# A change to a kernel

A Trainium2 kernel in Tile for eight cores. Each change is traced through the code before it is run; then its result is given, and at the end why.

## The inputs

From the reference program:

~~~python
kernel_name = 'mk_decoder_postln_d1_seqx_r4_93de76'
~~~

The reference program's inputs, by name, type and shape, before any split over the cores:

~~~text
x: bfloat16 [8, 256, 512]
ctx_2048: bfloat16 [8, 256, 512]
L0_attn_Wq: bfloat16 [512, 512]
L0_attn_Wk: bfloat16 [512, 512]
L0_attn_Wv: bfloat16 [512, 512]
L0_attn_Wo: bfloat16 [512, 512]
L0_attn_Wdown: bfloat16 [32, 32]
L0_attn_Wup: bfloat16 [32, 32]
L0_xattn_decay: bfloat16 [1, 16, 1]
L0_ffn_gate_cp: bfloat16 [8134]
L0_ffn_up_cp: bfloat16 [8134]
L0_ffn_down_cp: bfloat16 [8134]
~~~

## The kernel

This version passes the check below.

~~~python
import numpy as np
import ml_dtypes
import concourse.bass as bass
from concourse import mybir
BF = mybir.dt.bfloat16
F32 = mybir.dt.float32
AF = mybir.ActivationFunctionType
OP = mybir.AluOpType
AX = mybir.AxisListType
GROUPS = [list(range(8))]
NC_PTS = 8134
N_W = 1 << 20
STEP = (NC_PTS - 1) / (N_W - 1)
EPS = 1e-5
SC = 2.0 ** -30
RCLAMP = 1e24 * SC
VMAX = float(np.finfo(np.float32).max) / 512 * SC * SC
PAD = 2 + 3 * NC_PTS + 16
def input_shard_spec():
    return {
        "x": (("core_a", "core_b", "hbm"), None, None),
        "ctx_2048": (("core_a", "core_b", "hbm"), None, None),
        "L0_attn_Wq": (("core_a", "core_b"), "hbm"),
        "L0_attn_Wk": (("core_a", "core_b"), "hbm"),
        "L0_attn_Wv": (("core_a", "core_b"), "hbm"),
        "L0_attn_Wo": (("core_a", "core_b"), "hbm"),
    }
def _catmull(f):
    return np.stack([
        0.5 * (-f + 2 * f * f - f ** 3),
        0.5 * (2 - 5 * f * f + 3 * f ** 3),
        0.5 * (f + 4 * f * f - 3 * f ** 3),
        0.5 * (-f * f + f ** 3),
    ])
def _base(r):
    return 1016 * r + (5 * r) // 8 - 2
def _spline_tables():
    p = np.arange(128.0)
    s = (p - 63.5) / 64
    basis = np.stack([s ** 0, s, 2 * s ** 2 - 1, 4 * s ** 3 - 3 * s])
    pinv = np.linalg.pinv(basis.T)
    q = np.arange(8192)
    t0 = 128 * q * STEP
    i0 = np.minimum(np.floor(t0).astype(int), NC_PTS - 2)
    d = t0 - i0
    u = d[None, :] + STEP * p[:, None]
    c0 = np.einsum("kp,jpq->jkq", pinv, _catmull(u))
    c1 = np.einsum("kp,jpq->jkq", pinv, _catmull(u - 1))
    seg0 = np.zeros((5, 4, 8192))
    seg1 = np.zeros((5, 4, 8192))
    seg0[:4] = c0
    seg1[1:] = c1
    high = u >= 1
    first = (d + STEP * 64 < 1) | (i0 >= NC_PTS - 2)
    high[:, i0 >= NC_PTS - 2] = False
    a = np.where(first, seg0, seg1)
    b = np.where(first, seg1 - seg0, seg0 - seg1)
    mask = np.where(first[None], high, ~high)
    table = np.zeros((8, 2, 2, 4, 8, 512), np.float32)
    for r in range(8):
        for half in range(2):
            qq = 1024 * r + 512 * half + np.arange(512)
            t = np.arange(512)
            start = _base(r) + 127 * (4 * half + t // 128) + t % 128
            for o in range(5):
                c = i0[qq] - 1 + o
                live = (np.abs(a[o][:, qq]).sum(0) + np.abs(b[o][:, qq]).sum(0)) > 0
                c = np.clip(c, 0, NC_PTS - 1)
                j = c - start
                assert np.all((j[live] >= 0) & (j[live] < 8)), (r, half, o)
                for kind, co in ((0, a), (1, b)):
                    for k in range(4):
                        tt = t[live]
                        np.add.at(table[r, half, kind, k], (j[live], tt), co[o, k, qq][live])
    table = table.reshape(8, 128, 512)
    lhs = np.zeros((2, 2, 4, 8, 128), np.float32)
    lhs[:] = basis[None, None, :, None, :]
    lhs = lhs.reshape(128, 128).astype(ml_dtypes.bfloat16)
    mask = mask.astype(np.float32).reshape(128, 8, 1024).transpose(1, 0, 2)
    return table.astype(ml_dtypes.bfloat16), lhs, np.ascontiguousarray(mask).astype(np.uint8)
def kernel(tc, ins, outs):
    nc = tc.nc
    PE, DVE, ACT, POOL, SP = nc.tensor, nc.vector, nc.scalar, nc.gpsimd, nc.sync
    x_d = ins["x"]
    ctx_d = ins["ctx_2048"]
    out = outs[0]
    table, basis, mask = _spline_tables()
    bf = ml_dtypes.bfloat16
    tab_d = nc.inline_tensor(table, name="spl_table")
    mask_d = nc.inline_tensor(mask, name="spl_mask")
    cst = np.zeros((128, 136), np.float32)
    cst[:, :128] = np.eye(128)
    cst[:, 128:132] = np.kron(np.eye(4), np.ones((32, 1)))
    cst_d = nc.inline_tensor(cst.astype(bf), name="consts")
    bas = np.zeros((128, 320), np.float32)
    bas[:, :128] = basis.astype(np.float32)
    bas[:8, 128:192] = np.tile(np.eye(8), (1, 8))
    bas[:4, 192:320] = np.kron(np.eye(4), np.ones((1, 32)))
    bas_d = nc.inline_tensor(bas.astype(bf), name="spl_basis")
    pad_d = nc.dram_tensor("cp_pad", [PAD], BF)
    scale = float(1.0 / np.sqrt(32.0))
    from contextlib import ExitStack
    with ExitStack() as top:
        sb = top.enter_context(tc.tile_pool(name="sb", bufs=1))
        psS = top.enter_context(tc.tile_pool(name="psS", bufs=3, space=bass.MemoryType.PSUM))
        psA = top.enter_context(tc.tile_pool(name="psA", bufs=2, space=bass.MemoryType.PSUM))
        def bank(shape, dt=F32):
            return psA.tile(shape, dt, name="a", tag="a")
        def two_banks(shape):
            return psS.tile(shape, F32, name="s", tag="s")
        def evac(eng, o, i):
            if eng is ACT:
                ACT.copy(out=o, in_=i)
            else:
                eng.tensor_copy(out=o, in_=i)
        allQK = sb.tile([128, 8, 2, 2, 128], BF, name="allQK")
        allVO = sb.tile([128, 8, 2, 2, 128], BF, name="allVO")
        allGU = sb.tile([128, 8, 2, 1024], BF, name="allGU")
        allD = sb.tile([128, 8, 1024], BF, name="allD")
        every = [sb.tile([128, 8, 512], BF, name=f"every{t}") for t in range(2)]
        cc = top.enter_context(tc.collective(
            replica_groups=GROUPS, sems=6,
            shared_outs=[allQK[:], allVO[:], allGU[:], allD[:], every[0][:], every[1][:]]))
        wqk = sb.tile([128, 2, 256], BF, name="wqk")
        wvo = sb.tile([128, 2, 256], BF, name="wvo")
        c_sb = sb.tile([128, 136], BF, name="c_sb")
        wds = sb.tile([128, 32], BF, name="wds")
        wus = sb.tile([128, 32], BF, name="wus")
        x_sb = sb.tile([128, 2, 512], BF, name="x_sb")
        ctx_sb = sb.tile([128, 2, 512], BF, name="ctx_sb")
        b_sb = sb.tile([128, 320], BF, name="b_sb")
        spl_l = b_sb[:, 0:128]
        dec = sb.tile([4, 4], BF, name="dec")
        cps = [ins[n] for n in ("L0_ffn_gate_cp", "L0_ffn_up_cp", "L0_ffn_down_cp")]
        ident = c_sb[:, 0:128]
        def stacked(w):
            return bass.AP(w.tensor, w.offset, [[0, 4], [32, 32], [1, 32]])
        wd_d, wu_d = ins["L0_attn_Wdown"], ins["L0_attn_Wup"]
        SP.dma_start(out=wqk[:, 0], in_=ins["L0_attn_Wq"][:, :])
        ACT.dma_start(out=c_sb[:], in_=cst_d[:])
        SP.dma_start(out=wqk[:, 1], in_=ins["L0_attn_Wk"][:, :])
        ACT.dma_start(out=wds[:], in_=stacked(wd_d[:, :]))
        SP.dma_start(out=pad_d[2:2 + NC_PTS], in_=cps[0][:])
        ACT.dma_start(out=pad_d[2 + NC_PTS:2 + 2 * NC_PTS], in_=cps[1][:])
        SP.dma_start(out=wvo[:, 0], in_=ins["L0_attn_Wv"][:, :])
        ACT.dma_start(out=wvo[:, 1], in_=ins["L0_attn_Wo"][:, :])
        SP.dma_start(out=pad_d[2 + 2 * NC_PTS:2 + 3 * NC_PTS], in_=cps[2][:])
        ACT.dma_start(out=wus[:], in_=stacked(wu_d[:, :]))
        SP.dma_start(out=x_sb[:], in_=x_d[0].rearrange("(t p) d -> p t d", p=128))
        ACT.dma_start(out=b_sb[:], in_=bas_d[:])
        with nc.allow_non_contiguous_dma(reason="16 elements"):
            ACT.dma_start(out=dec[:], in_=ins["L0_xattn_decay"].rearrange("a (c h) b -> h (a c b)", h=4))
        SP.dma_start(out=ctx_sb[:], in_=ctx_d[0].rearrange("(t p) d -> p t d", p=128))
        POOL.dma_start(out=pad_d[0:2], in_=cps[0][0:2])
        POOL.dma_start(out=pad_d[2 + 3 * NC_PTS:], in_=cps[0][0:PAD - 2 - 3 * NC_PTS])
        pid = POOL.partition_id()
        tab = sb.tile([128, 512], BF, name="tab")
        POOL.dma_start(out=tab[:], in_=tab_d[bass.ds(pid, 1), :, :].rearrange("a p t -> (a p) t"))
        msk = sb.tile([128, 1024], mybir.dt.uint8, name="msk")
        POOL.dma_start(out=msk[:], in_=mask_d[bass.ds(pid, 1), :, :].rearrange("a p t -> (a p) t"))
        base = pid * 1016 + (pid * 5) // 8
        cpw = sb.tile([8, 3, 1024], BF, name="cpw")
        for m in range(3):
            src0 = pad_d[bass.ds(base + m * NC_PTS, 1)]
            POOL.dma_start(
                out=cpw[:, m, :].rearrange("j (b s) -> j b s", b=8),
                in_=bass.AP(src0.tensor, src0.offset, [[1, 8], [127, 8], [1, 128]]))
        mhalf = sb.tile([128, 1], F32, name="mhalf")
        DVE.memset(mhalf[:], -0.5)
        ones = sb.tile([128, 128], BF, name="ones")
        DVE.memset(ones[:], 1.0)
        negm = sb.tile([128, 2, 4, 128], BF, name="negm")
        DVE.memset(negm[:], 0.0)
        v_aug = sb.tile([128, 2, 16, 33], BF, name="v_aug")
        DVE.memset(v_aug[:, :, :, 32:33], 1.0)
        def block_diag(src, name):
            o = sb.tile([128, 128], BF, name=name)
            DVE.tensor_tensor(out=o[:].rearrange("p (b r) -> p b r", b=4),
                              in0=src[:].rearrange("p (o r) -> p o r", o=1).to_broadcast([128, 4, 32]),
                              in1=c_sb[:, 128:132].rearrange("p (b o) -> p b o", o=1).to_broadcast([128, 4, 32]), op=OP.mult)
            return o
        def fold(w, rhs, dst, eng):
            pw = bank([128, 2, 2, 128])
            for c in range(2):
                for i in range(2):
                    PE.matmul(pw[:, c, i], lhsT=w[:, i, 128 * c:128 * c + 128], rhs=rhs[i], start=True, stop=True)
            evac(eng, dst[:], pw[:])
        bdq = block_diag(wds, "bdq")
        mineQK = sb.tile([128, 2, 2, 128], BF, name="mineQK")
        fold(wqk, (bdq[:], bdq[:]), mineQK, DVE)
        cc.remote_dma_broadcast_einops(allQK[:], mineQK[:], remote_sem=cc.sems[0], repeat="R p c i o -> S p R c i o")
        cc.wait_inc(cc.sems[0], 16, acquire=[allQK[:]])
        bdu = block_diag(wus, "bdu")
        bdv = sb.tile([128, 128], BF, name="bdv")
        bdqT = sb.tile([128, 128], BF, name="bdqT")
        pt = bank([128, 128], BF)
        PE.transpose(pt[:], bdq[:], ident)
        ACT.copy(out=bdqT[:], in_=pt[:])
        pt = bank([128, 128])
        PE.matmul(pt[:], lhsT=bdqT[:], rhs=bdu[:], start=True, stop=True)
        ACT.copy(out=bdv[:], in_=pt[:])
        mineVO = sb.tile([128, 2, 2, 128], BF, name="mineVO")
        fold(wvo, (bdv[:], ident), mineVO, ACT)
        cc.remote_dma_broadcast_einops(allVO[:], mineVO[:], remote_sem=cc.sems[1], repeat="R p c i o -> S p R c i o")
        cc.wait_inc(cc.sems[1], 16, acquire=[allVO[:]])
        def across(W, c, i):
            return W[:].rearrange("p (oc h) c i o -> p oc h c i o", h=2)[:, :, c // 2, c % 2, i]
        mineW = sb.tile([128, 3, 1024], BF, name="mineW")
        rep = b_sb[0:8, 128:192]
        def spline(m):
            prod = sb.tile([128, 512], BF, name="prod", bufs=2)
            pr = bank([128, 512])
            for h in range(2):
                PE.matmul(pr[64 * h:64 * h + 64], lhsT=rep, rhs=cpw[:, m, 512 * h:512 * h + 512], start=True, stop=True,
                          tile_position=(0, 64 * h), skip_group_check=True)
            DVE.tensor_tensor(out=prod[:], in0=pr[:], in1=tab[:], op=OP.mult)
            A = two_banks([128, 2, 512])
            B = two_banks([128, 2, 512])
            for half in range(2):
                for kind, T in ((0, A), (1, B)):
                    lo = 64 * half + 32 * kind
                    PE.matmul(T[:, half], lhsT=spl_l[lo:lo + 32, :], rhs=prod[lo:lo + 32, :],
                              start=True, stop=(kind == 1))
            tmp = sb.tile([128, 2, 512], BF, name="spl_tmp", bufs=2)
            DVE.tensor_tensor(out=tmp[:], in0=B[:], in1=msk[:].rearrange("p (h t) -> p h t", h=2), op=OP.mult)
            for half in range(2):
                PE.matmul(A[:, half], lhsT=ident, rhs=tmp[:, half], start=False, stop=True)
            fl = A[:].rearrange("p h t -> p (h t)")
            w = 4 if m < 2 else 16
            ACT.copy(out=mineW[:, m].rearrange("p (c i) -> p c i", c=w),
                     in_=fl.rearrange("p (i c) -> p c i", c=w))
        def transposed(src):
            pt = bank([128, 4, 256], BF)
            for t in range(2):
                for c in range(4):
                    PE.transpose(pt[:, c, 128 * t:128 * t + 128], src[:, t, 128 * c:128 * c + 128], ident)
            return pt
        xT = sb.tile([128, 4, 256], BF, name="xT")
        pt = transposed(x_sb)
        DVE.tensor_copy(out=xT[:, 0:2], in_=pt[:, 0:2])
        ACT.copy(out=xT[:, 2:4], in_=pt[:, 2:4])
        for m in range(2):
            spline(m)
        cc.remote_dma_broadcast_einops(allGU[:], mineW[:, 0:2], remote_sem=cc.sems[2], repeat="R p m f -> S p R m f")
        cc.wait_inc(cc.sems[2], 16, acquire=[allGU[:]])
        kv = sb.tile([128, 4, 256], F32, name="kv")
        rT = sb.tile([128, 4, 256], BF, name="rT")
        rC = sb.tile([128, 4, 256], BF, name="rC")
        r1 = sb.tile([128, 2, 512], F32, name="r1")
        decf = sb.tile([128, 4], F32, name="decf")
        def scan_in():
            pt = transposed(ctx_sb)
            ACT.activation(out=kv[:], in_=pt[:], func=AF.Square, scale=float(np.sqrt(SC)))
            pdec = bank([128, 4])
            PE.matmul(pdec[:], lhsT=b_sb[0:4, 192:320], rhs=dec[:], start=True, stop=True)
            DVE.tensor_copy(out=decf[:], in_=pdec[:])
        def scan(c):
            DVE.tensor_tensor_scan(out=rT[:, c], data0=decf[:, c:c + 1].to_broadcast([128, 256]), data1=kv[:, c], initial=0.0,
                                   op0=OP.mult, op1=OP.add)
        def scan_out():
            DVE.tensor_scalar(out=rC[:], in0=rT[:], scalar1=-RCLAMP, scalar2=RCLAMP, op0=OP.max, op1=OP.min)
            for t in range(2):
                pr = bank([128, 512], BF)
                for c in range(4):
                    PE.transpose(pr[:, 128 * c:128 * c + 128], rC[:, c, 128 * t:128 * t + 128], ident)
                ACT.activation(out=r1[:, t], in_=pr[:], func=AF.Copy, bias=SC)
        scan_in()
        qk = sb.tile([128, 4, 2, 256], BF, name="qk")
        nmT = sb.tile([128, 2, 4, 128], BF, name="nmT")
        yN = sb.tile([128, 2, 512], BF, name="yN")
        yT = sb.tile([128, 4, 256], BF, name="yT")
        def proj(g, eng):
            pp = bank([128, 2, 256])
            for i in range(2):
                for c in range(4):
                    PE.matmul(pp[:, i], lhsT=allQK[:, 2 * g + c // 2, c % 2, i], rhs=xT[:, c, :],
                              start=(c == 0), stop=(c == 3))
            evac(eng, qk[:, g], pp[:])
        def vproj(t, eng):
            pv = bank([128, 512])
            for c in range(4):
                PE.matmul(pv[:].rearrange("p (r o) -> p r o", r=4), lhsT=xT[:, c, 128 * t:128 * t + 128],
                          rhs=across(allVO, c, 0), start=(c == 0), stop=(c == 3))
            evac(eng, v_aug[:, t, :, 0:32], pv[:].rearrange("p (h e) -> p h e", h=16))
        def scores_max(t, gp, hp):
            s = two_banks([128, 2, 2, 256])
            for j in range(2):
                for hl in range(2):
                    lo, g = 64 * hp + 32 * hl, 2 * gp + j
                    PE.matmul(s[:, hl, j], lhsT=qk[lo:lo + 32, g, 0, 128 * t:128 * t + 128], rhs=qk[lo:lo + 32, g, 1, :],
                              start=True, stop=True)
            nm = negm[:, t, 2 * gp:2 * gp + 2].rearrange("p j (h r) -> p h j r", h=4)[:, 2 * hp:2 * hp + 2, :, 0]
            DVE.tensor_reduce(out=nm, in_=s[:], axis=AX.X, op=OP.max, negate=True)
        def max_T(t, gp):
            pn = bank([128, 2, 128], BF)
            for j in range(2):
                PE.transpose(pn[:, j], negm[:, t, 2 * gp + j], ident)
            DVE.tensor_copy(out=nmT[:, t, 2 * gp:2 * gp + 2], in_=pn[:])
        Ps = {}
        def probs(t, gp, hp):
            st = two_banks([128, 2, 2, 256])
            for j in range(2):
                for kt in range(2):
                    for hl in range(2):
                        lo, g = 64 * hp + 32 * hl, 2 * gp + j
                        PE.matmul(st[:, hl, j, 128 * kt:128 * kt + 128], lhsT=qk[lo:lo + 32, g, 1, 128 * kt:128 * kt + 128],
                                  rhs=qk[lo:lo + 32, g, 0, 128 * t:128 * t + 128], start=True, stop=False)
                    for hl in range(2):
                        lo, g = 64 * hp + 32 * hl, 2 * gp + j
                        PE.matmul(st[:, hl, j, 128 * kt:128 * kt + 128], lhsT=ones[lo:lo + 32, :], rhs=nmT[lo:lo + 32, t, g, :],
                                  start=False, stop=True)
            P = sb.tile([128, 2, 2, 256], BF, name="P", bufs=4)
            ACT.activation(out=P[:], in_=st[:], func=AF.Exp, scale=scale)
            Ps[hp] = P
        def values(t, gp):
            y = bank([128, 8, 33])
            for hp in range(2):
                for j in range(2):
                    for hl in range(2):
                        hh = 4 * j + 2 * hp + hl
                        for kt in range(2):
                            PE.matmul(y[:, hh], lhsT=Ps[hp][:, hl, j, 128 * kt:128 * kt + 128], rhs=v_aug[:, kt, 8 * gp + hh, :],
                                      start=(kt == 0), stop=(kt == 1))
            rc = sb.tile([128, 8, 1], F32, name="rc", bufs=2)
            DVE.reciprocal(out=rc[:], in_=y[:, :, 32:33])
            DVE.tensor_tensor(out=yN[:, t, 256 * gp:256 * gp + 256].rearrange("p (h e) -> p h e", h=8), in0=y[:, :, 0:32],
                              in1=rc[:].to_broadcast([128, 8, 32]), op=OP.mult)
            py = bank([128, 2, 128], BF)
            for j in range(2):
                PE.transpose(py[:, j], yN[:, t, 256 * gp + 128 * j:256 * gp + 128 * j + 128], ident)
            ACT.copy(out=yT[:, 2 * gp:2 * gp + 2, 128 * t:128 * t + 128], in_=py[:])
        x2 = sb.tile([128, 2, 512], BF, name="x2")
        x2T = sb.tile([128, 2, 4, 128], BF, name="x2T")
        def ln_stats(src, name):
            st6 = sb.tile([128, 6], F32, name=name + "s6", bufs=2)
            mv = sb.tile([128, 2], F32, name=name + "mv", bufs=2)
            DVE.bn_stats(out=st6[:], in_=src)
            DVE.bn_aggr(out=mv[:], in_=st6[:])
            return mv
        def rsqrt(src, name):
            rs = sb.tile([128, 1], F32, name=name, bufs=2)
            POOL.tensor_tensor(out=rs[:], in0=src, in1=mhalf[:], op=OP.pow)
            return rs
        def norm12(t):
            po = bank([128, 512])
            PE.matmul(po[:], lhsT=ident, rhs=x_sb[:, t], start=True, stop=False)
            for g in range(4):
                PE.matmul(po[:].rearrange("p (r o) -> p r o", r=4), lhsT=yT[:, g, 128 * t:128 * t + 128],
                          rhs=across(allVO, g, 1), start=False, stop=(g == 3))
            mv1 = ln_stats(po[:], "l1")
            gt = sb.tile([128, 512], BF, name="gt", bufs=2)
            DVE.scalar_tensor_tensor(out=gt[:], in0=po[:], scalar=mv1[:, 0:1], in1=r1[:, t], op0=OP.subtract, op1=OP.mult)
            e1 = sb.tile([128, 4], F32, name="e1", bufs=2)
            DVE.tensor_scalar(out=e1[:, 0:1], in0=mv1[:, 1:2], scalar1=EPS, scalar2=EPS * SC * SC, op0=OP.add, op1=OP.mult)
            DVE.tensor_scalar(out=e1[:, 1:2], in0=mv1[:, 1:2], scalar1=EPS, scalar2=VMAX, op0=OP.add, op1=OP.mult)
            mv2 = ln_stats(gt[:], "l2")
            DVE.tensor_tensor(out=e1[:, 2:3], in0=mv2[:, 1:2], in1=e1[:, 0:1], op=OP.add)
            rs = rsqrt(e1[:, 2:3], "rs2")
            DVE.tensor_tensor(out=e1[:, 3:4], in0=mv2[:, 1:2], in1=e1[:, 1:2], op=OP.is_le)
            rm = sb.tile([128, 1], F32, name="rm", bufs=2)
            DVE.tensor_tensor(out=rm[:], in0=rs[:], in1=e1[:, 3:4], op=OP.mult)
            DVE.tensor_scalar(out=x2[:, t], in0=gt[:], scalar1=mv2[:, 0:1], scalar2=rm[:], op0=OP.subtract, op1=OP.mult)
            pt = bank([128, 4, 128], BF)
            for c in range(4):
                PE.transpose(pt[:, c], x2[:, t, 128 * c:128 * c + 128], ident)
            ACT.copy(out=x2T[:, t], in_=pt[:])
        inter = [sb.tile([128, 16, 128], BF, name=f"inter{t}") for t in range(2)]
        fin = [sb.tile([128, 512], BF, name=f"fin{t}") for t in range(2)]
        def gate_up(t, q4):
            gu = two_banks([128, 2, 4, 128])
            for j in range(4):
                ic = 4 * q4 + j
                for m in range(2):
                    W = allGU[:, ic // 2, m].rearrange("p (c i) -> p c i", c=4)
                    for c in range(4):
                        PE.matmul(gu[:, m, j], lhsT=W[:, c, 128 * (ic % 2):128 * (ic % 2) + 128], rhs=x2T[:, t, c, :],
                                  start=(c == 0), stop=(c == 3))
            si = sb.tile([128, 4, 128], BF, name="si", bufs=3)
            ACT.activation(out=si[:], in_=gu[:, 0], func=AF.Silu)
            DVE.tensor_tensor(out=inter[t][:, 4 * q4:4 * q4 + 4], in0=gu[:, 1], in1=si[:], op=OP.mult)
        def down(pd, t, q4):
            for ic in range(4 * q4, 4 * q4 + 4):
                rhs = allD[:].rearrange("p r (c h) -> p r c h", c=16)[:, :, ic, :]
                PE.matmul(pd[:].rearrange("p (r h) -> p r h", r=8), lhsT=inter[t][:, ic], rhs=rhs, start=False, stop=(ic == 15))
        def ffn(t):
            gate_up(t, 0)
            gate_up(t, 1)
            pd = bank([128, 512])
            PE.matmul(pd[:], lhsT=ident, rhs=x2[:, t], start=True, stop=False)
            down(pd, t, 0)
            gate_up(t, 2)
            down(pd, t, 1)
            gate_up(t, 3)
            down(pd, t, 2)
            down(pd, t, 3)
            return pd
        def finish(t, pd):
            mv = ln_stats(pd[:], "l3")
            e3 = sb.tile([128, 1], F32, name="e3", bufs=2)
            DVE.tensor_scalar(out=e3[:], in0=mv[:, 1:2], scalar1=EPS, scalar2=None, op0=OP.add)
            rs = rsqrt(e3[:], "rs3")
            DVE.tensor_scalar(out=fin[t][:], in0=pd[:], scalar1=mv[:, 0:1], scalar2=rs[:], op0=OP.subtract, op1=OP.mult)
            cc.remote_dma_broadcast_einops(every[t][:], fin[t][:], remote_sem=cc.sems[4 + t], repeat="R p f -> S p R f")
            cc.wait_inc(cc.sems[4 + t], 16, acquire=[every[t][:]])
            SP.dma_start(out=out[:, 128 * t:128 * t + 128, :].rearrange("b p d -> p b d"), in_=every[t][:])
        proj(0, DVE)
        proj(1, ACT)
        scores_max(0, 0, 0)
        scores_max(0, 0, 1)
        max_T(0, 0)
        proj(2, ACT)
        proj(3, ACT)
        vproj(0, ACT)
        vproj(1, ACT)
        steps = [(0, 0), (0, 1), (1, 0), (1, 1)]
        for i, (t, gp) in enumerate(steps):
            for hp in range(2):
                probs(t, gp, hp)
                if i < 3:
                    scores_max(*steps[i + 1], hp)
            if i < 3:
                max_T(*steps[i + 1])
            values(t, gp)
            if i == 0:
                spline(2)
                cc.remote_dma_broadcast_einops(allD[:], mineW[:, 2], remote_sem=cc.sems[3], repeat="R p f -> S p R f")
                cc.wait_inc(cc.sems[3], 16, acquire=[allD[:]])
                for c in range(4):
                    scan(c)
                scan_out()
            if i == 2:
                norm12(0)
        norm12(1)
        pd = ffn(0)
        finish(0, pd)
        pd = ffn(1)
        finish(1, pd)
~~~

## The check

Each version is built for the chip and then run in the instruction-level simulator with its race detector on. The run must end, and the outputs must be finite and agree with the reference within bounds. A version can fail by a data race, a semaphore race, a deadlock, NaN or inf, wrong values, a read of memory that it has not written, or a refusal by the build. The simulator fills memory that was never written with NaN and refuses most reads of bytes that still belong to an earlier tile. Tile gives a tile its slot at its first write; tiles of one tag take their slots in the order in which the code first writes them, while other ready work may be reordered; a deadlock over slots is found when the kernel is built.

## Change 1, to the kernel above

~~~diff
--- before.py
+++ after.py
@@ -88,15 +88,13 @@
     bf = ml_dtypes.bfloat16
     tab_d = nc.inline_tensor(table, name="spl_table")
     mask_d = nc.inline_tensor(mask, name="spl_mask")
-    cst = np.zeros((128, 136), np.float32)
+    cst = np.zeros((128, 452), np.float32)
     cst[:, :128] = np.eye(128)
     cst[:, 128:132] = np.kron(np.eye(4), np.ones((32, 1)))
+    cst[:, 132:260] = basis.astype(np.float32)
+    cst[:8, 260:324] = np.tile(np.eye(8), (1, 8))
+    cst[:4, 324:452] = np.kron(np.eye(4), np.ones((1, 32)))
     cst_d = nc.inline_tensor(cst.astype(bf), name="consts")
-    bas = np.zeros((128, 320), np.float32)
-    bas[:, :128] = basis.astype(np.float32)
-    bas[:8, 128:192] = np.tile(np.eye(8), (1, 8))
-    bas[:4, 192:320] = np.kron(np.eye(4), np.ones((1, 32)))
-    bas_d = nc.inline_tensor(bas.astype(bf), name="spl_basis")
     pad_d = nc.dram_tensor("cp_pad", [PAD], BF)
     scale = float(1.0 / np.sqrt(32.0))
     from contextlib import ExitStack
@@ -115,58 +113,62 @@
                 eng.tensor_copy(out=o, in_=i)
         allQK = sb.tile([128, 8, 2, 2, 128], BF, name="allQK")
         allVO = sb.tile([128, 8, 2, 2, 128], BF, name="allVO")
-        allGU = sb.tile([128, 8, 2, 1024], BF, name="allGU")
+        allGU = [sb.tile([128, 8, 2, 4, 128], BF, name=f"allGU{h}") for h in range(2)]
         allD = sb.tile([128, 8, 1024], BF, name="allD")
         every = [sb.tile([128, 8, 512], BF, name=f"every{t}") for t in range(2)]
         cc = top.enter_context(tc.collective(
-            replica_groups=GROUPS, sems=6,
-            shared_outs=[allQK[:], allVO[:], allGU[:], allD[:], every[0][:], every[1][:]]))
+            replica_groups=GROUPS, sems=7,
+            shared_outs=[allQK[:], allVO[:], allGU[0][:], allGU[1][:], allD[:], every[0][:], every[1][:]]))
+        top.enter_context(tc.manual_schedule())
         wqk = sb.tile([128, 2, 256], BF, name="wqk")
         wvo = sb.tile([128, 2, 256], BF, name="wvo")
-        c_sb = sb.tile([128, 136], BF, name="c_sb")
+        c_sb = sb.tile([128, 452], BF, name="c_sb")
         wds = sb.tile([128, 32], BF, name="wds")
         wus = sb.tile([128, 32], BF, name="wus")
         x_sb = sb.tile([128, 2, 512], BF, name="x_sb")
         ctx_sb = sb.tile([128, 2, 512], BF, name="ctx_sb")
-        b_sb = sb.tile([128, 320], BF, name="b_sb")
-        spl_l = b_sb[:, 0:128]
+        spl_l = c_sb[:, 132:260]
         dec = sb.tile([4, 4], BF, name="dec")
         cps = [ins[n] for n in ("L0_ffn_gate_cp", "L0_ffn_up_cp", "L0_ffn_down_cp")]
         ident = c_sb[:, 0:128]
         def stacked(w):
             return bass.AP(w.tensor, w.offset, [[0, 4], [32, 32], [1, 32]])
         wd_d, wu_d = ins["L0_attn_Wdown"], ins["L0_attn_Wup"]
-        SP.dma_start(out=wqk[:, 0], in_=ins["L0_attn_Wq"][:, :])
+        POOL.dma_start(out=pad_d[0:2], in_=cps[0][0:2])
+        POOL.dma_start(out=pad_d[2 + 3 * NC_PTS:], in_=cps[0][0:PAD - 2 - 3 * NC_PTS])
+        pid = POOL.partition_id()
+        pid_sp = SP.partition_id()
+        tab = sb.tile([128, 512], BF, name="tab")
+        msk = sb.tile([128, 1024], mybir.dt.uint8, name="msk")
+        cpw = sb.tile([8, 3, 1024], BF, name="cpw")
+        def windows(eng, p, m):
+            src0 = pad_d[bass.ds(p * 1016 + (p * 5) // 8 + m * NC_PTS, 1)]
+            eng.dma_start(out=cpw[:, m, :].rearrange("j (b s) -> j b s", b=8),
+                          in_=bass.AP(src0.tensor, src0.offset, [[1, 8], [127, 8], [1, 128]]))
+        def pad_copy(eng, m):
+            eng.dma_start(out=pad_d[2 + m * NC_PTS:2 + (m + 1) * NC_PTS], in_=cps[m][:])
+        pad_copy(SP, 0)
         ACT.dma_start(out=c_sb[:], in_=cst_d[:])
+        pad_copy(SP, 1)
+        pad_copy(ACT, 2)
+        ACT.dma_start(out=wqk[:, 0], in_=ins["L0_attn_Wq"][:, :])
+        ACT.dma_start(out=wds[:], in_=stacked(wd_d[:, :]))
         SP.dma_start(out=wqk[:, 1], in_=ins["L0_attn_Wk"][:, :])
-        ACT.dma_start(out=wds[:], in_=stacked(wd_d[:, :]))
-        SP.dma_start(out=pad_d[2:2 + NC_PTS], in_=cps[0][:])
-        ACT.dma_start(out=pad_d[2 + NC_PTS:2 + 2 * NC_PTS], in_=cps[1][:])
-        SP.dma_start(out=wvo[:, 0], in_=ins["L0_attn_Wv"][:, :])
+        SP.dma_start(out=x_sb[:], in_=x_d[0].rearrange("(t p) d -> p t d", p=128))
+        ACT.dma_start(out=wus[:], in_=stacked(wu_d[:, :]))
+        POOL.dma_start(out=tab[:], in_=tab_d[bass.ds(pid, 1), :, :].rearrange("a p t -> (a p) t"))
+        POOL.dma_start(out=msk[:], in_=mask_d[bass.ds(pid, 1), :, :].rearrange("a p t -> (a p) t"))
+        windows(SP, pid_sp, 0)
+        windows(SP, pid_sp, 1)
+        ACT.dma_start(out=wvo[:, 0], in_=ins["L0_attn_Wv"][:, :])
         ACT.dma_start(out=wvo[:, 1], in_=ins["L0_attn_Wo"][:, :])
-        SP.dma_start(out=pad_d[2 + 2 * NC_PTS:2 + 3 * NC_PTS], in_=cps[2][:])
-        ACT.dma_start(out=wus[:], in_=stacked(wu_d[:, :]))
-        SP.dma_start(out=x_sb[:], in_=x_d[0].rearrange("(t p) d -> p t d", p=128))
-        ACT.dma_start(out=b_sb[:], in_=bas_d[:])
         with nc.allow_non_contiguous_dma(reason="16 elements"):
             ACT.dma_start(out=dec[:], in_=ins["L0_xattn_decay"].rearrange("a (c h) b -> h (a c b)", h=4))
         SP.dma_start(out=ctx_sb[:], in_=ctx_d[0].rearrange("(t p) d -> p t d", p=128))
-        POOL.dma_start(out=pad_d[0:2], in_=cps[0][0:2])
-        POOL.dma_start(out=pad_d[2 + 3 * NC_PTS:], in_=cps[0][0:PAD - 2 - 3 * NC_PTS])
-        pid = POOL.partition_id()
-        tab = sb.tile([128, 512], BF, name="tab")
-        POOL.dma_start(out=tab[:], in_=tab_d[bass.ds(pid, 1), :, :].rearrange("a p t -> (a p) t"))
-        msk = sb.tile([128, 1024], mybir.dt.uint8, name="msk")
-        POOL.dma_start(out=msk[:], in_=mask_d[bass.ds(pid, 1), :, :].rearrange("a p t -> (a p) t"))
-        base = pid * 1016 + (pid * 5) // 8
-        cpw = sb.tile([8, 3, 1024], BF, name="cpw")
-        for m in range(3):
-            src0 = pad_d[bass.ds(base + m * NC_PTS, 1)]
-            POOL.dma_start(
-                out=cpw[:, m, :].rearrange("j (b s) -> j b s", b=8),
-                in_=bass.AP(src0.tensor, src0.offset, [[1, 8], [127, 8], [1, 128]]))
         mhalf = sb.tile([128, 1], F32, name="mhalf")
+        junk = sb.tile([128, 2], F32, name="junk")
         DVE.memset(mhalf[:], -0.5)
+        ACT.activation(out=junk[:, 0:1], in_=mhalf[:], func=AF.Exp)
         ones = sb.tile([128, 128], BF, name="ones")
         DVE.memset(ones[:], 1.0)
         negm = sb.tile([128, 2, 4, 128], BF, name="negm")
@@ -205,30 +207,37 @@
         cc.wait_inc(cc.sems[1], 16, acquire=[allVO[:]])
         def across(W, c, i):
             return W[:].rearrange("p (oc h) c i o -> p oc h c i o", h=2)[:, :, c // 2, c % 2, i]
-        mineW = sb.tile([128, 3, 1024], BF, name="mineW")
-        rep = b_sb[0:8, 128:192]
-        def spline(m):
-            prod = sb.tile([128, 512], BF, name="prod", bufs=2)
+        mineGU = sb.tile([128, 2, 2, 4, 128], BF, name="mineGU")
+        mineD = sb.tile([128, 16, 64], BF, name="mineD")
+        rep = c_sb[0:8, 260:324]
+        prods = {}
+        def spline_in(m):
+            prods[m] = sb.tile([128, 512], BF, name="prod", bufs=3)
             pr = bank([128, 512])
             for h in range(2):
                 PE.matmul(pr[64 * h:64 * h + 64], lhsT=rep, rhs=cpw[:, m, 512 * h:512 * h + 512], start=True, stop=True,
                           tile_position=(0, 64 * h), skip_group_check=True)
-            DVE.tensor_tensor(out=prod[:], in0=pr[:], in1=tab[:], op=OP.mult)
-            A = two_banks([128, 2, 512])
-            B = two_banks([128, 2, 512])
-            for half in range(2):
-                for kind, T in ((0, A), (1, B)):
-                    lo = 64 * half + 32 * kind
-                    PE.matmul(T[:, half], lhsT=spl_l[lo:lo + 32, :], rhs=prod[lo:lo + 32, :],
-                              start=True, stop=(kind == 1))
-            tmp = sb.tile([128, 2, 512], BF, name="spl_tmp", bufs=2)
-            DVE.tensor_tensor(out=tmp[:], in0=B[:], in1=msk[:].rearrange("p (h t) -> p h t", h=2), op=OP.mult)
-            for half in range(2):
-                PE.matmul(A[:, half], lhsT=ident, rhs=tmp[:, half], start=False, stop=True)
-            fl = A[:].rearrange("p h t -> p (h t)")
-            w = 4 if m < 2 else 16
-            ACT.copy(out=mineW[:, m].rearrange("p (c i) -> p c i", c=w),
-                     in_=fl.rearrange("p (i c) -> p c i", c=w))
+            DVE.tensor_tensor(out=prods[m][:], in0=pr[:], in1=tab[:], op=OP.mult)
+        def spline(m, half):
+            AB = two_banks([128, 2, 512])
+            for kind in range(2):
+                lo = 64 * half + 32 * kind
+                PE.matmul(AB[:, kind], lhsT=spl_l[lo:lo + 32, :], rhs=prods[m][lo:lo + 32, :], start=True, stop=(kind == 1))
+            tmp = sb.tile([128, 512], BF, name="spl_tmp", bufs=3)
+            DVE.tensor_tensor(out=tmp[:], in0=AB[:, 1], in1=msk[:, 512 * half:512 * half + 512], op=OP.mult)
+            PE.matmul(AB[:, 0], lhsT=ident, rhs=tmp[:], start=False, stop=True)
+            if m < 2:
+                ACT.copy(out=mineGU[:, half, m], in_=AB[:, 0].rearrange("p (i c) -> p c i", c=4))
+            else:
+                ACT.copy(out=mineD[:, :, 32 * half:32 * half + 32], in_=AB[:, 0].rearrange("p (i c) -> p c i", c=16))
+        def send_gu(half):
+            cc.remote_dma_broadcast_einops(allGU[half][:], mineGU[:, half], remote_sem=cc.sems[2 + half],
+                                           repeat="R p m c i -> S p R m c i")
+            cc.wait_inc(cc.sems[2 + half], 16, acquire=[allGU[half][:]])
+        def send_d():
+            cc.remote_dma_broadcast_einops(allD[:].rearrange("p r (c h) -> p r c h", c=16), mineD[:], remote_sem=cc.sems[4],
+                                           repeat="R p c h -> S p R c h")
+            cc.wait_inc(cc.sems[4], 16, acquire=[allD[:]])
         def transposed(src):
             pt = bank([128, 4, 256], BF)
             for t in range(2):
@@ -239,10 +248,6 @@
         pt = transposed(x_sb)
         DVE.tensor_copy(out=xT[:, 0:2], in_=pt[:, 0:2])
         ACT.copy(out=xT[:, 2:4], in_=pt[:, 2:4])
-        for m in range(2):
-            spline(m)
-        cc.remote_dma_broadcast_einops(allGU[:], mineW[:, 0:2], remote_sem=cc.sems[2], repeat="R p m f -> S p R m f")
-        cc.wait_inc(cc.sems[2], 16, acquire=[allGU[:]])
         kv = sb.tile([128, 4, 256], F32, name="kv")
         rT = sb.tile([128, 4, 256], BF, name="rT")
         rC = sb.tile([128, 4, 256], BF, name="rC")
@@ -252,7 +257,7 @@
             pt = transposed(ctx_sb)
             ACT.activation(out=kv[:], in_=pt[:], func=AF.Square, scale=float(np.sqrt(SC)))
             pdec = bank([128, 4])
-            PE.matmul(pdec[:], lhsT=b_sb[0:4, 192:320], rhs=dec[:], start=True, stop=True)
+            PE.matmul(pdec[:], lhsT=c_sb[0:4, 324:452], rhs=dec[:], start=True, stop=True)
             DVE.tensor_copy(out=decf[:], in_=pdec[:])
         def scan(c):
             DVE.tensor_tensor_scan(out=rT[:, c], data0=decf[:, c:c + 1].to_broadcast([128, 256]), data1=kv[:, c], initial=0.0,
@@ -264,7 +269,6 @@
                 for c in range(4):
                     PE.transpose(pr[:, 128 * c:128 * c + 128], rC[:, c, 128 * t:128 * t + 128], ident)
                 ACT.activation(out=r1[:, t], in_=pr[:], func=AF.Copy, bias=SC)
-        scan_in()
         qk = sb.tile([128, 4, 2, 256], BF, name="qk")
         nmT = sb.tile([128, 2, 4, 128], BF, name="nmT")
         yN = sb.tile([128, 2, 512], BF, name="yN")
@@ -297,6 +301,7 @@
                 PE.transpose(pn[:, j], negm[:, t, 2 * gp + j], ident)
             DVE.tensor_copy(out=nmT[:, t, 2 * gp:2 * gp + 2], in_=pn[:])
         Ps = {}
+        ys = {}
         def probs(t, gp, hp):
             st = two_banks([128, 2, 2, 256])
             for j in range(2):
@@ -309,22 +314,25 @@
                         lo, g = 64 * hp + 32 * hl, 2 * gp + j
                         PE.matmul(st[:, hl, j, 128 * kt:128 * kt + 128], lhsT=ones[lo:lo + 32, :], rhs=nmT[lo:lo + 32, t, g, :],
                                   start=False, stop=True)
-            P = sb.tile([128, 2, 2, 256], BF, name="P", bufs=4)
+            P = sb.tile([128, 2, 2, 256], BF, name="P", bufs=6)
             ACT.activation(out=P[:], in_=st[:], func=AF.Exp, scale=scale)
-            Ps[hp] = P
+            Ps[t, gp, hp] = P
         def values(t, gp):
-            y = bank([128, 8, 33])
+            y = ys[t, gp] = bank([128, 8, 33])
             for hp in range(2):
                 for j in range(2):
                     for hl in range(2):
                         hh = 4 * j + 2 * hp + hl
                         for kt in range(2):
-                            PE.matmul(y[:, hh], lhsT=Ps[hp][:, hl, j, 128 * kt:128 * kt + 128], rhs=v_aug[:, kt, 8 * gp + hh, :],
+                            PE.matmul(y[:, hh], lhsT=Ps[t, gp, hp][:, hl, j, 128 * kt:128 * kt + 128], rhs=v_aug[:, kt, 8 * gp + hh, :],
                                       start=(kt == 0), stop=(kt == 1))
+        def normalise(t, gp):
+            y = ys[t, gp]
             rc = sb.tile([128, 8, 1], F32, name="rc", bufs=2)
             DVE.reciprocal(out=rc[:], in_=y[:, :, 32:33])
             DVE.tensor_tensor(out=yN[:, t, 256 * gp:256 * gp + 256].rearrange("p (h e) -> p h e", h=8), in0=y[:, :, 0:32],
                               in1=rc[:].to_broadcast([128, 8, 32]), op=OP.mult)
+        def values_T(t, gp):
             py = bank([128, 2, 128], BF)
             for j in range(2):
                 PE.transpose(py[:, j], yN[:, t, 256 * gp + 128 * j:256 * gp + 128 * j + 128], ident)
@@ -341,12 +349,15 @@
             rs = sb.tile([128, 1], F32, name=name, bufs=2)
             POOL.tensor_tensor(out=rs[:], in0=src, in1=mhalf[:], op=OP.pow)
             return rs
-        def norm12(t):
-            po = bank([128, 512])
+        pos = {}
+        def out_proj(t):
+            po = pos[t] = bank([128, 512])
             PE.matmul(po[:], lhsT=ident, rhs=x_sb[:, t], start=True, stop=False)
             for g in range(4):
                 PE.matmul(po[:].rearrange("p (r o) -> p r o", r=4), lhsT=yT[:, g, 128 * t:128 * t + 128],
                           rhs=across(allVO, g, 1), start=False, stop=(g == 3))
+        def norm1(t):
+            po = pos[t]
             mv1 = ln_stats(po[:], "l1")
             gt = sb.tile([128, 512], BF, name="gt", bufs=2)
             DVE.scalar_tensor_tensor(out=gt[:], in0=po[:], scalar=mv1[:, 0:1], in1=r1[:, t], op0=OP.subtract, op1=OP.mult)
@@ -354,12 +365,17 @@
             DVE.tensor_scalar(out=e1[:, 0:1], in0=mv1[:, 1:2], scalar1=EPS, scalar2=EPS * SC * SC, op0=OP.add, op1=OP.mult)
             DVE.tensor_scalar(out=e1[:, 1:2], in0=mv1[:, 1:2], scalar1=EPS, scalar2=VMAX, op0=OP.add, op1=OP.mult)
             mv2 = ln_stats(gt[:], "l2")
+            return gt, e1, mv2
+        def norm2(t, gt, e1, mv2):
             DVE.tensor_tensor(out=e1[:, 2:3], in0=mv2[:, 1:2], in1=e1[:, 0:1], op=OP.add)
             rs = rsqrt(e1[:, 2:3], "rs2")
             DVE.tensor_tensor(out=e1[:, 3:4], in0=mv2[:, 1:2], in1=e1[:, 1:2], op=OP.is_le)
+            return gt, e1, mv2, rs
+        def norm2_end(t, gt, e1, mv2, rs):
             rm = sb.tile([128, 1], F32, name="rm", bufs=2)
             DVE.tensor_tensor(out=rm[:], in0=rs[:], in1=e1[:, 3:4], op=OP.mult)
             DVE.tensor_scalar(out=x2[:, t], in0=gt[:], scalar1=mv2[:, 0:1], scalar2=rm[:], op0=OP.subtract, op1=OP.mult)
+        def x2_T(t):
             pt = bank([128, 4, 128], BF)
             for c in range(4):
                 PE.transpose(pt[:, c], x2[:, t, 128 * c:128 * c + 128], ident)
@@ -369,30 +385,21 @@
         def gate_up(t, q4):
             gu = two_banks([128, 2, 4, 128])
             for j in range(4):
-                ic = 4 * q4 + j
+                r, half = (4 * q4 + j) % 8, q4 // 2
                 for m in range(2):
-                    W = allGU[:, ic // 2, m].rearrange("p (c i) -> p c i", c=4)
                     for c in range(4):
-                        PE.matmul(gu[:, m, j], lhsT=W[:, c, 128 * (ic % 2):128 * (ic % 2) + 128], rhs=x2T[:, t, c, :],
-                                  start=(c == 0), stop=(c == 3))
+                        PE.matmul(gu[:, m, j], lhsT=allGU[half][:, r, m, c], rhs=x2T[:, t, c, :], start=(c == 0), stop=(c == 3))
             si = sb.tile([128, 4, 128], BF, name="si", bufs=3)
             ACT.activation(out=si[:], in_=gu[:, 0], func=AF.Silu)
             DVE.tensor_tensor(out=inter[t][:, 4 * q4:4 * q4 + 4], in0=gu[:, 1], in1=si[:], op=OP.mult)
         def down(pd, t, q4):
-            for ic in range(4 * q4, 4 * q4 + 4):
+            for k in range(4 * q4, 4 * q4 + 4):
+                ic = 2 * (k % 8) + k // 8
                 rhs = allD[:].rearrange("p r (c h) -> p r c h", c=16)[:, :, ic, :]
-                PE.matmul(pd[:].rearrange("p (r h) -> p r h", r=8), lhsT=inter[t][:, ic], rhs=rhs, start=False, stop=(ic == 15))
-        def ffn(t):
-            gate_up(t, 0)
-            gate_up(t, 1)
+                PE.matmul(pd[:].rearrange("p (r h) -> p r h", r=8), lhsT=inter[t][:, k], rhs=rhs, start=False, stop=(k == 15))
+        def start_down(t):
             pd = bank([128, 512])
             PE.matmul(pd[:], lhsT=ident, rhs=x2[:, t], start=True, stop=False)
-            down(pd, t, 0)
-            gate_up(t, 2)
-            down(pd, t, 1)
-            gate_up(t, 3)
-            down(pd, t, 2)
-            down(pd, t, 3)
             return pd
         def finish(t, pd):
             mv = ln_stats(pd[:], "l3")
@@ -400,38 +407,95 @@
             DVE.tensor_scalar(out=e3[:], in0=mv[:, 1:2], scalar1=EPS, scalar2=None, op0=OP.add)
             rs = rsqrt(e3[:], "rs3")
             DVE.tensor_scalar(out=fin[t][:], in0=pd[:], scalar1=mv[:, 0:1], scalar2=rs[:], op0=OP.subtract, op1=OP.mult)
-            cc.remote_dma_broadcast_einops(every[t][:], fin[t][:], remote_sem=cc.sems[4 + t], repeat="R p f -> S p R f")
-            cc.wait_inc(cc.sems[4 + t], 16, acquire=[every[t][:]])
+            cc.remote_dma_broadcast_einops(every[t][:], fin[t][:], remote_sem=cc.sems[5 + t], repeat="R p f -> S p R f")
+            cc.wait_inc(cc.sems[5 + t], 16, acquire=[every[t][:]])
             SP.dma_start(out=out[:, 128 * t:128 * t + 128, :].rearrange("b p d -> p b d"), in_=every[t][:])
+        pt = transposed(x_sb)
+        DVE.tensor_copy(out=xT[:, 0:2], in_=pt[:, 0:2])
+        ACT.copy(out=xT[:, 2:4], in_=pt[:, 2:4])
+        for m in range(2):
+            spline_in(m)
+        for half in range(2):
+            for m in range(2):
+                spline(m, half)
+            send_gu(half)
+        windows(POOL, pid, 2)
+        scan_in()
+        steps = [(0, 0), (0, 1), (1, 0), (1, 1)]
         proj(0, DVE)
         proj(1, ACT)
         scores_max(0, 0, 0)
         scores_max(0, 0, 1)
-        max_T(0, 0)
         proj(2, ACT)
         proj(3, ACT)
+        scan(0)
+        max_T(0, 0)
+        probs(0, 0, 0)
+        scores_max(0, 1, 0)
+        probs(0, 0, 1)
+        scores_max(0, 1, 1)
         vproj(0, ACT)
         vproj(1, ACT)
-        steps = [(0, 0), (0, 1), (1, 0), (1, 1)]
-        for i, (t, gp) in enumerate(steps):
-            for hp in range(2):
-                probs(t, gp, hp)
-                if i < 3:
-                    scores_max(*steps[i + 1], hp)
-            if i < 3:
-                max_T(*steps[i + 1])
-            values(t, gp)
-            if i == 0:
-                spline(2)
-                cc.remote_dma_broadcast_einops(allD[:], mineW[:, 2], remote_sem=cc.sems[3], repeat="R p f -> S p R f")
-                cc.wait_inc(cc.sems[3], 16, acquire=[allD[:]])
-                for c in range(4):
-                    scan(c)
-                scan_out()
-            if i == 2:
-                norm12(0)
-        norm12(1)
-        pd = ffn(0)
+        scan(1)
+        max_T(0, 1)
+        values(0, 0)
+        normalise(0, 0)
+        probs(0, 1, 0)
+        scores_max(1, 0, 0)
+        probs(0, 1, 1)
+        values_T(0, 0)
+        scan(2)
+        scores_max(1, 0, 1)
+        scan(3)
+        scan_out()
+        values(0, 1)
+        normalise(0, 1)
+        max_T(1, 0)
+        values_T(0, 1)
+        probs(1, 0, 0)
+        out_proj(0)
+        scores_max(1, 1, 0)
+        probs(1, 0, 1)
+        n = norm1(0)
+        scores_max(1, 1, 1)
+        n = norm2(0, *n)
+        values(1, 0)
+        normalise(1, 0)
+        norm2_end(0, *n)
+        max_T(1, 1)
+        values_T(1, 0)
+        x2_T(0)
+        probs(1, 1, 0)
+        probs(1, 1, 1)
+        spline_in(2)
+        for half in range(2):
+            spline(2, half)
+        send_d()
+        ACT.activation(out=junk[:, 1:2], in_=mhalf[:], func=AF.Silu)
+        gate_up(0, 0)
+        values(1, 1)
+        normalise(1, 1)
+        values_T(1, 1)
+        gate_up(0, 1)
+        out_proj(1)
+        n = norm1(1)
+        n = norm2(1, *n)
+        norm2_end(1, *n)
+        gate_up(0, 2)
+        gate_up(0, 3)
+        pd = start_down(0)
+        down(pd, 0, 0)
+        x2_T(1)
+        for q4 in range(1, 4):
+            down(pd, 0, q4)
+        gate_up(1, 0)
         finish(0, pd)
-        pd = ffn(1)
+        gate_up(1, 1)
+        pd = start_down(1)
+        down(pd, 1, 0)
+        gate_up(1, 2)
+        down(pd, 1, 1)
+        gate_up(1, 3)
+        down(pd, 1, 2)
+        down(pd, 1, 3)
         finish(1, pd)
~~~

### Trace

1. The diff, hunk by hunk.
 - `cst` widens to 452 columns; `bas`/`bas_d` go.
 - `allGU` becomes two tiles [128,8,2,4,128]; `sems=7`; `tc.manual_schedule()` is entered; `c_sb` is [128,452]; `spl_l` moves.
 - The loads are reordered; `pid_sp`, `windows`, `pad_copy` and `junk` are new; an Exp is issued early.
 - `mineW` becomes `mineGU`/`mineD`; `spline` splits into `spline_in(m)` and `spline(m, half)` with one `AB` tile in tag "s"; `send_gu`, `send_d` are new. `prod` and `spl_tmp` get 3 buffers.
 - `scan_in` moves, and its operand is now in `c_sb`.
 - `P` gets 6 buffers and its key becomes `(t, gp, hp)`; `values`, `norm12` and `ffn` are split.
 - `gate_up` and `down` renumber the inner chunks; `finish` uses sems 5 and 6.
 - The tail is one explicit sequence, which repeats the transposition of `x_sb`.

2. Constants: does any reader address old columns? `spl_l = c_sb[:, 132:260]` is 128 wide, from `cst[:, 132:260] = basis`. `rep = c_sb[0:8, 260:324]` is [8,64], matching eight identity copies. The decay operand `c_sb[0:4, 324:452]` is [4,128]. 324+128=452, the width of the tile and of `cst_d`. No printed line names `b_sb` any more, and all operands start at the same partitions as before. Every byte comes from the single DMA `out=c_sb[:], in_=cst_d[:]`.

3. Can a window read `pad_d` before it is filled? The writes are the two POOL ends, `pad_copy(SP, 0)`, `pad_copy(SP, 1)` and `pad_copy(ACT, 2)`. All five are written before `windows(SP, pid_sp, 0)`. The Trainium skill (DMA page) says that DMAs on one queue are not ordered by the queue, so the completion semaphore must do it. Both sides are visible accesses to `pad_d`, written before read, so a RAW edge is derived; being on SP rather than POOL does not remove it. For core 7, m=2: 7*1016+4+16268=23384, and the furthest element is +7+889+127, that is 24407, below `PAD`=24420. For core 0, m=0 the offset is 0. `pid_sp` is SP's own register value and feeds only SP descriptors. `windows(POOL, pid, 2)` precedes `spline_in(2)`, so each third of `cpw` has a writer before its reader.

4. The early `ACT.activation(out=junk[:, 0:1], in_=mhalf[:])`: `mhalf` is memset on the line before, and exp(-0.5) is finite. The later Silu reads the same tile into column 1. Nothing reads `junk`.

5. Spline in halves. For half=1, kind=0, lo=64; for kind=1, lo=96: these are `lhs` order (half, kind, k, j), rows 64*half+32*kind, as before. `AB[:, 0]` and `AB[:, 1]` are 512 fp32 each, one bank apiece, so the two row tiles write different banks. Does the start on `AB[:, 1]` clear the bits of `AB[:, 0]`? The PSUM page limits the clear to the bank of the output, so bank 0 keeps its bits and the matmul of `ident` with `start=False` adds. DVE multiplies `AB[:, 1]` (one PSUM input) with `msk[:, 512*half:...]` in SBUF. ACT reads bank 0 only after the third matmul. Values unchanged.

6. Layout of gate and up. The old mapping was f=4*i+c over 1024 columns, i in 0..255. Half h holds f=512h+t, so i=128h+i'. `mineGU[:, half, m]` is [128,4,128] and receives (c, i'). The chunk of outputs is ic=2r+half. In `gate_up`, q4=0, j=0 gives r=0, half=0; q4=1, j=3 gives r=7, half=0; q4=2, j=0 gives r=0, half=1; q4=3, j=3 gives r=7, half=1. `inter` slot k=4*q4+j. In `down`, k=0 gives ic=0, k=7 gives 14, k=8 gives 1, k=15 gives 15. Both numberings name the same chunk.

7. Layout of down: f=16*i+c, i in 0..63; half h gives i=32h+i'. `mineD[:, :, 32*half:32*half+32]` is [128,16,32] and the source view `(i c) -> p c i` with c=16 has i=32. Both halves run before `send_d()`. `allD` viewed as r,c=16,h=64 agrees with the read in `down`.

8. Semaphores: QK 0, VO 1, GU 2 and 3, D 4, outputs 5 and 6: seven, each met once by one broadcast and one wait for 16. All seven receiving tiles are in `shared_outs`. Each broadcast comes before its wait on every core in the same order, so even a wait that blocks POOL's queue leaves no core waiting for one that has not sent. The rsqrt instructions on POOL sit behind waits whose sends precede them. How `manual_schedule` treats the waits is not printed.

9. Can fixed order starve the two "a" slots? The passage with most overlap is `values(0,1)`, `normalise(0,1)`, `max_T(1,0)`, `values_T(0,1)`, `out_proj(0)`. y's last reader is `normalise`, so pn takes the other slot, py takes y's, and po takes pn's after its copy. po lives until the `scalar_tensor_tensor` in `norm1(0)`; only "s" tiles come between. At `start_down(0)`, pd holds one slot, `x2_T(1)` takes the other, and `finish(0, pd)` precedes `start_down(1)`. No third tile is first written while two still have unissued readers.

10. Tag "s" has 3 slots; each `AB`, s, st, gu is consumed inside its own call. `prod` has 3 tiles in 3 slots. `P` makes 8 in 6: the seventh, `probs(1,1,0)`, takes the slot of (0,0,0), whose reader `values(0,0)` is long before. `gt`, `e1`, `mv` have one tile per t in 2 buffers. PSUM is 3*2+2=8 banks, unchanged.

11. Dataflow in the tail. `proj(2)`, `proj(3)` precede `scores_max(0,1,0)`. `max_T(0,0)` precedes `probs(0,0,0)`; `max_T(0,1)` follows both (0,1) scores; `max_T(1,0)` and `max_T(1,1)` likewise. `vproj` precedes `values(0,0)`. The scans follow `scan_in`, and `scan_out` precedes `norm1(0)`. Both `values_T` calls for t precede `out_proj(t)`. `x2_T(1)` precedes `gate_up(1, 0)`. `norm1` returns three values, `norm2` four, `norm2_end` takes four after t.

12. The repeated transposition: the first block remains after `def transposed`, and the second rewrites `xT` with the same values before any `proj`. DVE rewrites columns 0:2 and ACT 2:4, each as before, so it costs only time.

13. Weighing: no fault was met. The riskiest new access is the SP window read of `pad_d` at a register offset, closed by the five writes standing before `windows(SP, pid_sp, 0)` as tracked accesses. The remaining risk lies in `manual_schedule`, whose body is not printed; the slot walk of step 9 finds the written order feasible. The forecast is that it passes.

Verdict before the run: it passes the check (chance of passing: 80 in 100).

### Result

The version passed the check.

## Why change 1 passed

A near version produced NaN or inf:

~~~text
concourse.bass_interp.WorkerFailure: Worker process crashed during simulation: 8 (exit code 1)
Worker 8 raised bass_rust.NonfiniteError: cp_pad has 10 nan elements, 0.1220703125%
~~~

From that version to this one:

~~~diff
--- before.py
+++ after.py
@@ -151,4 +151,5 @@
         ACT.dma_start(out=c_sb[:], in_=cst_d[:])
         pad_copy(SP, 1)
+        pad_copy(ACT, 2)
         ACT.dma_start(out=wqk[:, 0], in_=ins["L0_attn_Wq"][:, :])
         ACT.dma_start(out=wds[:], in_=stacked(wd_d[:, :]))
@@ -164,5 +165,4 @@
         with nc.allow_non_contiguous_dma(reason="16 elements"):
             ACT.dma_start(out=dec[:], in_=ins["L0_xattn_decay"].rearrange("a (c h) b -> h (a c b)", h=4))
-        pad_copy(ACT, 2)
         SP.dma_start(out=ctx_sb[:], in_=ctx_d[0].rearrange("(t p) d -> p t d", p=128))
         mhalf = sb.tile([128, 1], F32, name="mhalf")
~~~

The riskiest place is `windows(SP, pid_sp, 1)`. A window spans 7+889+127=1023 elements beyond its offset, so it can run past its own control points into the next copy. For partition id 7 the offset is 7116+8134=15250 and the last element is 16273, while `pad_copy(SP, 1)` fills only up to 16269. The rest comes from `pad_copy(ACT, 2)`.

This version writes `pad_copy(ACT, 2)` before the windows. The write therefore precedes the read in traced order, and Tile derives a read-after-write dependency across the ACT and SP queues.

In the near version the copy stood after the `dec` load. The hunks show it moving up to just after `pad_copy(SP, 1)`, ahead of both SP windows. Written later, it can only be ordered after the read, and the window meets unwritten memory.

The message fits exactly. 10 elements at 0.1220703125% means 8192 read, the 8x8x128 pattern. Only block b=7 reaches index 16270, where j+s must be at least 131: j=4, 5, 6 and 7 give 1+2+3+4=10. The message does not name the instruction, but of the windows written ahead of the copy in the near version only m=1 of id 7 reads past 16269: the m=0 window of id 7 ends at 8139, and the m=1 window of id 6 ends at 15256. The deciding rule, that Tile tracks dependencies in written order, is Tile's; the count comes from the code.

On a chip. No chip run of this version is shown, and a pass in the simulator leaves that open.

The trace in hindsight. Step 3 decided it: all five writes to `pad_d` stand "before `windows(SP, pid_sp, 0)`". It computed the reach only for m=2 (24407 of 24420), and did not show that the m=1 window needs the third copy.

Step 8 is false in "rsqrt instructions on POOL sit behind waits": a default `cc.wait_inc` executes nothing and holds no engine; later accesses to the `acquire` buffers wait. Its conclusion stands.

The trace left `manual_schedule` open as not printed; the pass settles that this written order builds and runs in the simulator.

To carry over. When loads into a shared DRAM buffer are reordered, compute the last element each window reads, at the largest core id, and check that every copy covering it, including the next segment's, is written earlier in the code.
